# A change to a kernel

A Trainium2 kernel in raw Bass for eight cores. Each change is traced through the code before it is run; then its result is given, and at the end why.

## The inputs

From the reference program:

~~~python
kernel_name = 'mk_seq_preln_d1_jaxref_1024_ed0070'
def setup_inputs(seed: int = 0):
    np.random.seed(seed)
    _w = jnp.asarray
    def _L0_attn_setup():
        import jax, jax.numpy as jnp
        import numpy as np
        NUM_HEADS = 16
        USE_MASKING = True
        NEG_INF = -1000000000.0
        key = jax.random.key(seed)
        k1, k2 = jax.random.split(key)
        B, S, D = (2, 2048, 1024)
        x = jax.random.normal(k1, (B, S, D), dtype=jnp.float32)
        qkv_weights = jax.random.normal(k2, (D, 3 * D), dtype=jnp.float32) * (1.0 / np.sqrt(D))
        return {'x': x, 'qkv_weights': qkv_weights}
    _L0_attn_in = _L0_attn_setup()
    def _L0_ffn_setup():
        import jax, jax.numpy as jnp
        import numpy as np
        B, S, H = (2, 1024, 1024)
        DFF = 2048
        E = 8
        TOPK = 2
        def _expert_ffn(x, w1, b1, w2, b2, wg, bg, w3, b3):
            x1 = jnp.einsum('bsh,hf->bsf', x, w1) + b1
            x2 = jnp.einsum('bsh,hf->bsf', x, w2) + b2
            z = x1 * x2
            s = jax.nn.silu(jnp.einsum('bsf,fg->bsg', z, wg) + bg)
            return jnp.einsum('bsg,gh->bsh', s, w3) + b3
        key = jax.random.key(seed)
        ks = jax.random.split(key, 12)
        sc = 0.02
        return {'x': jax.random.normal(ks[0], (B, S, H), jnp.float32), 'gate_w': jax.random.normal(ks[1], (H, E), jnp.float32) * sc, 'gate_b': jnp.zeros((E,), jnp.float32), 'w1': jax.random.normal(ks[2], (E, H, DFF), jnp.float32) * sc, 'b1': jnp.zeros((E, DFF), jnp.float32), 'w2': jax.random.normal(ks[3], (E, H, DFF), jnp.float32) * sc, 'b2': jnp.zeros((E, DFF), jnp.float32), 'wg': jax.random.normal(ks[4], (E, DFF, DFF), jnp.float32) * sc, 'bg': jnp.zeros((E, DFF), jnp.float32), 'w3': jax.random.normal(ks[5], (E, DFF, H), jnp.float32) * sc, 'b3': jnp.zeros((E, H), jnp.float32)}
    _L0_ffn_in = _L0_ffn_setup()
    _d = {
        "L0_attn_x": _L0_attn_in["x"],
        "L0_attn_qkv_weights": _L0_attn_in["qkv_weights"],
        "L0_ffn_gate_w": _L0_ffn_in["gate_w"],
        "L0_ffn_gate_b": _L0_ffn_in["gate_b"],
        "L0_ffn_w1": _L0_ffn_in["w1"],
        "L0_ffn_b1": _L0_ffn_in["b1"],
        "L0_ffn_w2": _L0_ffn_in["w2"],
        "L0_ffn_b2": _L0_ffn_in["b2"],
        "L0_ffn_wg": _L0_ffn_in["wg"],
        "L0_ffn_bg": _L0_ffn_in["bg"],
        "L0_ffn_w3": _L0_ffn_in["w3"],
        "L0_ffn_b3": _L0_ffn_in["b3"],
    }
    _x0 = _d["L0_attn_x"]
    _d["L0_attn_x"] = jax.random.normal(jax.random.fold_in(jax.random.key(seed), 1), (4, 4096, 1024), dtype=_x0.dtype)
    del _x0
    return _d
~~~

## The kernel

This version passes the check below. Parts that the changes do not touch are left out, as marked.

~~~python
import numpy as np
import ml_dtypes
import collections
from contextlib import ExitStack
import concourse.bass as bass
import concourse.mybir as mybir
from concourse.bass_utils import run_bass_kernel_spmd
F32 = mybir.dt.float32
BF16 = mybir.dt.bfloat16
I32 = mybir.dt.int32
AF = mybir.ActivationFunctionType
ALU = mybir.AluOpType
AX = mybir.AxisListType
B, S, D = 4, 4096, 1024
NH, DH = 16, 64
E, DFF = 8, 2048
NT = 16
NT_SEQ = 32
HC = 8
FC = DFF // 128
GC = DFF // 128
NEG = -1.0e9
NHP = NH // 2
NPB = 6
PLAG = 3
def attention_order():
    ev = []
    def put(time, kind, hp, a, h=0, b=0):
        ev.append((time, len(ev), kind, hp, a, h, b))
# ... lines 30 to 62 left out
    order, ring, count = [], [None] * 3, collections.Counter()
    n = 0
    for _, _, kind, hp, a, h, b in ev:
        slot = before = None
# ... lines 67 to 74 left out
ORDER = attention_order()
TAKEN = {"K": "a_k", "Q": "a_q", "V": "v_v", "M": "v_m", "T": "v_t", "S": "a_p", "X": "v_x"}
TB = 256
NTT = TB // 128
CAP = 2048 // TB
NBLK = 4096 // TB + E - 1
NDYN = NBLK - E
NFIRST = 33
NCH = 20
CHUNK = 4096
CST = {}
_o = 0
for _n, _w in (("iota8", 8), ("kT", CAP), ("tri", 64), ("ib", NDYN), ("b1", E), ("icp", NCH), ("pcol", 1), ("slot", NBLK * NTT)):
    CST[_n] = (_o, _o + _w)
    _o += _w
NCST = _o
DX = D + 8
SEMS = (
# ... lines 93 to 100 left out
def build_program():
    nc = bass.Bass("TRN2", target_bir_lowering=False)
    din = {}
    din["x_seq"] = nc.dram_tensor("x_seq", [NT_SEQ, 128, D], F32, kind="ExternalInput").ap()
    din["wq"] = nc.dram_tensor("wq", [NHP * 128, D], F32, kind="ExternalInput").ap()
    din["wk"] = nc.dram_tensor("wk", [NHP // 2 * 128, 2 * D], F32, kind="ExternalInput").ap()
    din["wv"] = nc.dram_tensor("wv", [NHP // 2 * 128, 2 * D], F32, kind="ExternalInput").ap()
    din["gate_w"] = nc.dram_tensor("gate_w", [D, E], F32, kind="ExternalInput").ap()
    din["gate_b"] = nc.dram_tensor("gate_b", [1, E], F32, kind="ExternalInput").ap()
    din["wtab"] = nc.dram_tensor("wtab", [E * NCH * 128, CHUNK], F32, kind="ExternalInput").ap()
    din["btab"] = nc.dram_tensor("btab", [E * 128, 48], F32, kind="ExternalInput").ap()
    din["b3"] = nc.dram_tensor("b3", [E, D], F32, kind="ExternalInput").ap()
    din["cst"] = nc.dram_tensor("cst", [128, NCST], F32, kind="ExternalInput").ap()
    din["cbf"] = nc.dram_tensor("cbf", [128, 7 * 128], BF16, kind="ExternalInput").ap()
    din["ident_f"] = nc.dram_tensor("ident_f", [128, 128], F32, kind="ExternalInput").ap()
    out_hbm = nc.dram_tensor("out", [(NT + 1) * 128, D], F32, kind="ExternalOutput").ap()
    scr = {}
    scr["wq"] = nc.dram_tensor("scr_wq", [NHP * 128, D], BF16, kind="Internal").ap()
    scr["wk"] = nc.dram_tensor("scr_wk", [NHP // 2 * 128, 2 * D], BF16, kind="Internal").ap()
    scr["wv"] = nc.dram_tensor("scr_wv", [NHP // 2 * 128, 2 * D], BF16, kind="Internal").ap()
    scr["att"] = nc.dram_tensor("scr_att", [NT, 128, D], F32, kind="Internal").ap()
    scr["w"] = nc.dram_tensor("scr_w", [(E - 1) * NCH * 128, CHUNK], BF16, kind="Internal").ap()
    scr["b3"] = nc.dram_tensor("scr_b3", [E, D], BF16, kind="Internal").ap()
    scr["xd"] = nc.dram_tensor("scr_xd", [NBLK * TB, DX // 2], F32, kind="Internal").ap()
    with ExitStack() as ctx:
        sb = lambda n, s_, dt: ctx.enter_context(nc.sbuf_tensor(n, s_, dt))
        sm = {n: ctx.enter_context(nc.semaphore(n)) for n in SEMS}
        xst_sem = [ctx.enter_context(nc.semaphore(f"q_xst{j}")) for j in range(8)]
        wq_sem, wk_sem, wv_sem = (ctx.enter_context(nc.semaphore(f"q_w{j}")) for j in "qkv")
        qs_sem = [ctx.enter_context(nc.semaphore(f"q_qs{j}")) for j in range(2)]
        att_sem = [ctx.enter_context(nc.semaphore(f"q_att{j}")) for j in range(4)]
        xo_sem = [ctx.enter_context(nc.semaphore(f"q_xo{j}")) for j in range(NT // 4)]
        w_sem = [ctx.enter_context(nc.semaphore(f"g_w{c}")) for c in range(NCH)]
        ws_sem = [ctx.enter_context(nc.semaphore(f"q_ws{c}")) for c in range(NCH)]
        bs_sem = [ctx.enter_context(nc.semaphore(f"q_bs{j}")) for j in range(2)]
        b_sem = [ctx.enter_context(nc.semaphore(f"g_b{j}")) for j in range(2)]
        b3_sem = [ctx.enter_context(nc.semaphore(f"g_b3{j}")) for j in range(2)]
        y_sem = [ctx.enter_context(nc.semaphore(f"g_y{j}")) for j in range(NTT)]
# ... lines 139 to 153 left out
        asb = lambda n, s_, dt: actx.enter_context(nc.sbuf_tensor(n, s_, dt))
        aps = lambda n, s_, dt: actx.enter_context(nc.psum_tensor(n, s_, dt))
# ... lines 156 to 163 left out
        with ExitStack() as lctx:
            lsb = lambda n, s_, dt: lctx.enter_context(nc.sbuf_tensor(n, s_, dt))
# ... lines 166 to 170 left out
            psTR = [lctx.enter_context(nc.psum_tensor(f"psTR{j}", [128, 1024], BF16)) for j in range(4)]
        kT = [asb(f"kT{j}", [128, S], BF16) for j in range(4)]
# ... lines 173 to 176 left out
        att = [asb(f"att{j}", [128, 512], F32) for j in range(4)]
# ... lines 178 to 181 left out
        ring = [aps(f"ring{j}", [128, 1024], F32) for j in range(3)]
        acc = aps("acc", [128, 1024], F32)
        actx.close()
        with ExitStack() as l2ctx:
            l2sb = lambda n, s_, dt: l2ctx.enter_context(nc.sbuf_tensor(n, s_, dt))
            l2ps = lambda n, s_, dt: l2ctx.enter_context(nc.psum_tensor(n, s_, dt))
            junk2 = l2sb("junk2", [128, D], BF16)
            xn2 = l2sb("xn2", [128, NT * DX // 2], F32)
            xn2b = xn2[:, :].bitcast(BF16)
            xn2T = [l2sb(f"xn2T{j}", [128, HC * 128], BF16) for j in range(2)]
            x2 = l2sb("x2", [128, NT * D], F32)
            atl = [l2sb(f"atl{j}", [128, D], F32) for j in range(NT)]
            sm1 = l2sb("sm1", [128, NT], F32)
            sq1 = l2sb("sq1", [128, NT], F32)
            st2 = l2sb("st2", [128, 5 * NT], F32)
# ... lines 197 to 202 left out
            pos = l2sb("pos", [128, NT * E], F32)
            top = l2sb("top", [128, 4 * NT], F32)
            cmpk = l2sb("cmpk", [128, 64], F32)
            cmpb = l2sb("cmpb", [128, NDYN * E], F32)
            e8 = l2sb("e8", [128, 4 * E], F32)
            eb = l2sb("eb", [128, 2 * NDYN], F32)
            far = l2sb("far", [128, NT * E], F32)
            psT2 = [l2ps(f"psT2{j}", [128, 1024], BF16) for j in range(2)]
            psG = [l2ps(f"psG{j}", [128, 512], F32) for j in range(2)]
            psR = l2ps("psR", [128, 512], F32)
            psN = l2ps("psN", [128, 512], F32)
        fsb = lambda n, s_, dt: ctx.enter_context(nc.sbuf_tensor(n, s_, dt))
# ... lines 215 to 223 left out
        y_sb = fsb("y_sb", [128, NTT * D], F32)
        bias = [fsb(f"bias{j}", [128, 48], F32) for j in range(2)]
        b3r = [fsb(f"b3r{j}", [2, D], BF16) for j in range(2)]
        with ExitStack() as wctx:
            wbuf = [wctx.enter_context(nc.sbuf_tensor(f"wbuf{c}", [128, CHUNK], BF16)) for c in range(NCH)]
        psA1 = [ctx.enter_context(nc.psum_tensor(f"psA1{j}", [128, 512], F32)) for j in range(2)]
        psA2 = [ctx.enter_context(nc.psum_tensor(f"psA2{j}", [128, 512], F32)) for j in range(2)]
        psB = [ctx.enter_context(nc.psum_tensor(f"psB{j}", [128, 512], F32)) for j in range(2)]
        psC = [ctx.enter_context(nc.psum_tensor(f"psC{j}", [128, 512], F32)) for j in range(2)]
        def cc(name):
            return cst[:, CST[name][0]:CST[name][1]]
        def te(buf):
            return buf[:, :].rearrange("p (t e) -> p t e", e=E)
        def per_tile(ap):
            return ap.rearrange("p (t o) -> p t o", o=1).broadcast_to([128, NT, E])
        def per_expert(ap, n):
            return ap.rearrange("p (o e) -> p o e", o=1).broadcast_to([128, n, E])
        def sync_program(q):
# ... lines 242 to 248 left out
            def load_q(hp):
                q.dma_start(out=wq_sl[:, :], in_=scr["wq"][hp * 128:(hp + 1) * 128, :]).then_inc(wq_sem, 16)
            def load_k(p2):
                q.dma_start(out=wk_sl[:, :], in_=scr["wk"][p2 * 128:(p2 + 1) * 128, :]).then_inc(wk_sem, 16)
            def load_v(p2):
                q.dma_start(out=wv_sl[:, :], in_=scr["wv"][p2 * 128:(p2 + 1) * 128, :]).then_inc(wv_sem, 16)
            def swap_q(hp):
                q.wait_ge(sm["a_q"], 4 * (hp + 1))
                buf = qT[hp % 2]
                for k in range(2):
                    q.dma_start(out=buf[64 * k:64 * k + 64, 2048:4096],
                                in_=buf[64 - 64 * k:128 - 64 * k, 0:2048]).then_inc(qs_sem[hp % 2], 16)
            def store_att(hp):
                for g in range(4):
                    n = hp * 4 + g
                    q.wait_ge(sm["v_x"], 2 * n + 2)
                    q.dma_start(out=scr["att"][4 * g:4 * g + 4, :, hp * 128:(hp + 1) * 128].rearrange("a p d -> p a d"),
                                in_=att[n % 4][:, :].rearrange("p (a d) -> p a d", a=4)).then_inc(att_sem[n % 4], 16)
# ... lines 267 to 285 left out
                q.wait_ge(att_sem[j], 16 * NHP)
            for i in range(NT):
                q.dma_start(out=x2[:, i * D:(i + 1) * D], in_=din["x_seq"][2 * i]).then_inc(xo_sem[i // 4], 16)
                q.dma_start(out=atl[i][:, :], in_=scr["att"][i]).then_inc(xo_sem[i // 4], 16)
            for i in range(NT):
                q.wait_ge(sm["v_add"], i + 1)
                q.dma_start(out=out_hbm[i * 128:(i + 1) * 128, :], in_=x2[:, i * D:(i + 1) * D]).then_inc(sm["q_x2d"], 16)
            q.dma_start(out=out_hbm[NT * 128:, :], in_=x2[:, 0:D]).then_inc(sm["q_x2d"], 16)
            q.wait_ge(sm["g_xd"], 32 * 16)
            q.wait_ge(sm["q_x2d"], 16 * (NT + 1))
            def load_biases(e):
                q.dma_start(out=bias[e % 2][:, :], in_=din["btab"][e * 128:(e + 1) * 128, :]).then_inc(bs_sem[e % 2], 16)
                q.dma_start(out=b3r[e % 2][0:1, :], in_=scr["b3"][e:e + 1, :]).then_inc(bs_sem[e % 2], 16)
            def load_piece(e, c):
                q.wait_ge(sm["g_cast"], 16 * (5 * e + c // 4 + 2))
                r = (e * NCH + c) * 128
                q.dma_start(out=wbuf[c][:, :], in_=scr["w"][r:r + 128, :]).then_inc(ws_sem[c], 16)
            load_biases(0)
            for c in range(NCH):
                load_piece(0, c)
            for b in range(E - 1):
                if b + 1 < E:
                    if b:
                        q.wait_ge(sm["a_s"], GC * b)
                        q.wait_ge(sm["v_z"], FC * b)
                        q.wait_ge(sm["p_c"], 2 * NTT * b)
                    load_biases(b + 1)
                if b + 1 < E - 1:
                    for c in range(16):
                        if c < 8:
                            q.wait_ge(sm["p_a"], FC * b + 4 * (c // 2) + 4)
                        else:
                            q.wait_ge(sm["p_b"], GC * b + 2 * (c - 8) + 2)
                        load_piece(b + 1, c)
                if b + 1 < E - 1:
                    for hh in range(2):
                        for c in (16 + 2 * hh, 17 + 2 * hh):
                            q.wait_ge(sm["p_c"], 2 * NTT * b + NTT * (hh + 1))
                            load_piece(b + 1, c)
        def gpsimd_program(g):
            for buf, nm, sem in ((wk_sl, "wk", sm["g_wk0"]), (wq_sl, "wq", sm["g_wq0"]), (wv_sl, "wv", sm["g_wv0"])):
                g.dma_start(out=buf[:, :], in_=din[nm][0:128, :]).then_inc(sem, 16)
            g.dma_start(out=gb_sb[:, :], in_=din["gate_b"]).then_inc(sm["g_gate"], 16)
            g.dma_start(out=gw_sb[:, :].rearrange("p (c e) -> p c e", c=HC),
                        in_=din["gate_w"].rearrange("(c p) e -> p c e", p=128)).then_inc(sm["g_gate"], 16)
            g.memset(ones_sb[:, :], 1.0).then_inc(sm["g_ones"], 1)
            g.memset(zero_sb[:, 0:D // 2], 0.0).then_inc(sm["g_ones"], 1)
# ... lines 333 to 342 left out
            def cast(n):
                g.wait_ge(sm["g_cast"], 16 * (n + 1))
                g.dma_start(out=scr["w"][n * rows:(n + 1) * rows, :],
                            in_=din["wtab"][n * rows:(n + 1) * rows, :]).then_inc(sm["g_cast"], 16)
            def piece_free(b, c):
                if c < 8:
                    g.wait_ge(sm["p_a"], FC * (b - 1) + 4 * (c // 2) + 4)
                elif c < 16:
                    g.wait_ge(sm["p_b"], GC * (b - 1) + 2 * (c - 8) + 2)
                else:
                    g.wait_ge(sm["p_c"], 2 * NTT * (b - 1) + NTT * ((c - 16) // 2 + 1))
# ... lines 354 to 359 left out
            for i in range(NT):
                for dst in (dst1, dst2):
                    g.indirect_dma_start(out=scr["xd"], out_offset=bass.IndirectOffsetOnAxis(ap=dst[:, i:i + 1], axis=0),
                                         in_=xn2[:, i * DX // 2:(i + 1) * DX // 2], in_offset=None).then_inc(sm["g_xd"], 16)
            last_row = g.to_reg((E - 1) * NCH * 128 - 1)
            def add_rows(b):
                for tt in range(NTT):
                    if tt:
                        g.wait_ge(y_sem[tt - 1], 16 * (b + 1))
                    elif b:
                        g.wait_ge(y_sem[NTT - 1], 16 * b)
                    g.wait_ge(sm["v_y"], b * 2 * NTT + NTT + tt + 1)
                    g.indirect_dma_start(out=out_hbm,
                                         out_offset=bass.IndirectOffsetOnAxis(ap=trow[b % 2][:, tt:tt + 1], axis=0),
                                         in_=y_sb[:, tt * D:(tt + 1) * D], in_offset=None,
                                         compute_op=ALU.add).then_inc(y_sem[tt], 16)
            for b in range(E - 2):
                add_rows(b)
                if NFIRST + b < (E - 1) * NCH // 4:
                    cast(NFIRST + b)
            for c in range(NCH):
                piece_free(E - 1, c)
                r = ((E - 1) * NCH + c) * 128
                g.dma_start(out=wbuf[c][:, :], in_=din["wtab"][r:r + 128, :]).then_inc(w_sem[c], 16)
            add_rows(E - 2)
            g.wait_ge(sm["g_cast"], 16 * ((E - 1) * NCH // 4 + 1))
            for b in range(E, NBLK):
                j, d = b % 2, b - E
                g.wait_ge(sm["a_s"], GC * (b - 1))
                g.wait_ge(sm["v_z"], FC * (b - 1))
                g.wait_ge(sm["p_c"], 2 * NTT * (b - 1))
                g.indirect_dma_start(out=bias[j][:, :], out_offset=None, in_=din["btab"],
                                     in_offset=bass.IndirectOffsetOnAxis(ap=idxb[:, d:d + 1], axis=0)
                                     ).then_inc(b_sem[j], 16)
                g.indirect_dma_start(out=b3r[j][:, :], out_offset=None, in_=scr["b3"],
                                     in_offset=bass.IndirectOffsetOnAxis(ap=idx3[0:2, d:d + 1], axis=0)
                                     ).then_inc(b3_sem[j], 16)
                for c in range(NCH):
                    piece_free(b, c)
                    g.indirect_dma_start(out=wbuf[c][:, :], out_offset=None, in_=scr["w"],
                                         in_offset=bass.IndirectOffsetOnAxis(
                                             ap=idxw[:, d * NCH + c:d * NCH + c + 1], axis=0),
                                         bounds_check=last_row, oob_is_err=False
                                         ).then_inc(w_sem[c], 16)
                add_rows(b - 1)
            add_rows(NBLK - 1)
            for j in range(NTT):
                g.wait_ge(y_sem[j], 16 * NBLK)
        def tensor_program(t):
            t.wait_ge(sm["q_const"], 48)
# ... lines 410 to 545 left out
            def rows_back(b, tt):
                if tt == 0:
                    t.wait_ge(sm["q_xr"], 16 * (b + 1))
                if b >= 2:
                    t.wait_ge(sm["v_y"], (b - 1) * 2 * NTT)
                for hc in range(HC):
                    ins = t.transpose(psC[tt % 2][:, :].bitcast(BF16)[:, hc * 128:(hc + 1) * 128],
                                      xrowb[:, tt * DX + hc * 128: tt * DX + (hc + 1) * 128], ident_bf)
                ins.then_inc(sm["p_xt"], 1)
# ... lines 555 to 557 left out
            for b in range(NBLK):
                x = xT[b % 2]
                t.wait_ge(sm["v_xT2"], NTT * (b + 1))
                for f in range(FC):
                    j, m = f % 2, b * FC + f
                    if f % 4 == 0:
                        for c in (f // 2, f // 2 + 1):
                            t.wait_ge(ws_sem[c] if b < E - 1 else w_sem[c], 16 * (b + 1 if b < E - 1 else b + 2 - E))
                    if m >= 2:
                        t.wait_ge(sm["v_z"], m - 1)
                    for ps, wb in ((psA2, wbuf[f // 4 * 2 + 1]), (psA1, wbuf[f // 4 * 2])):
                        for hc in range(HC):
                            o = hc * 512 + (f % 4) * 128
                            ins = t.matmul(ps[j][:, 0:TB], wb[:, o:o + 128], x[:, hc * TB:(hc + 1) * TB],
                                           start=(hc == 0), stop=(hc == HC - 1))
                        ins.then_inc(sm["p_a2" if ps is psA2 else "p_a"], 1)
                for gc in range(GC):
                    j, m = gc % 2, b * GC + gc
                    if gc % 2 == 0:
                        c = 8 + gc // 2
                        t.wait_ge(ws_sem[c] if b < E - 1 else w_sem[c], 16 * (b + 1 if b < E - 1 else b + 2 - E))
                    if m >= 2:
                        t.wait_ge(sm["a_s"], m - 1)
                    for f in range(FC):
                        if gc == 0:
                            t.wait_ge(sm["v_z"], b * FC + f + 1)
                        o = f * 256 + (gc % 2) * 128
                        ins = t.matmul(psB[j][:, 0:TB], wbuf[8 + gc // 2][:, o:o + 128],
                                       z_sb[:, f * TB:(f + 1) * TB], start=(f == 0), stop=(f == FC - 1))
                    ins.then_inc(sm["p_b"], 1)
                    if b + 1 < NBLK and gc in (6, 9):
                        rows_back(b + 1, (gc - 6) // 3)
                if b + 1 < NBLK:
                    t.wait_ge(sm["v_xT2"], NTT * (b + 2))
                if b < E:
                    t.wait_ge(bs_sem[b % 2], 32 * (b // 2 + 1))
                else:
                    t.wait_ge(b3_sem[b % 2], 16 * ((b - E) // 2 + 1))
                for m in range(2 * NTT):
                    hh, tt = m // NTT, m % NTT
                    n = b * 2 * NTT + m
# ... lines 599 to 602 left out
                    for gc in range(GC):
                        if gc % 8 == 0:
                            c = 16 + hh * 2 + gc // 8
                            t.wait_ge(ws_sem[c] if b < E - 1 else w_sem[c], 16 * (b + 1 if b < E - 1 else b + 2 - E))
                        if m == 0:
                            t.wait_ge(sm["a_s"], b * GC + gc + 1)
                        ins = t.matmul(psC[m % 2][:, :], s_sb[:, gc * TB + tt * 128:gc * TB + (tt + 1) * 128],
                                       wbuf[16 + hh * 2 + gc // 8][:, (gc % 8) * 512:(gc % 8 + 1) * 512],
                                       start=False, stop=(gc == GC - 1))
                    ins.then_inc(sm["p_c"], 1)
        def vector_program(v):
            own = [0]
            def step(ins):
                ins.then_inc(sm["v_self"], 1)
                own[0] += 1
            def settle():
                v.wait_ge(sm["v_self"], own[0])
            v.wait_ge(sm["q_const"], 48)
            v.tensor_scalar(zero_sb[:, D // 2:D // 2 + 1], cc("pcol"), float(NT * 128), None,
                            ALU.add).then_inc(sm["v_tok"], 1)
# ... lines 623 to 635 left out
            def scales(n4):
                v.wait_ge(sm["a_sd"], n4 + 1)
                step(v.reciprocal(sd1[n4 % 2][:, 4:8], sd1[n4 % 2][:, 0:4]))
                settle()
                v.scalar_tensor_tensor(sd1[n4 % 2][:, 8:12],
                                       mv[n4 % 2][:, :].rearrange("p (k o) -> p k o", o=2)[:, :, 0], -1.0,
                                       sd1[n4 % 2][:, 4:8], ALU.mult, ALU.mult).then_inc(sm["v_nb"], 1)
# ... lines 643 to 656 left out
            for kind, hp, a, h, b, slot, before in ORDER:
# ... lines 658 to 698 left out
                elif kind == "X":
# ... lines 700 to 707 left out
                    v.tensor_tensor(att[n4 % 4][:, :].rearrange("p (t h f) -> p t h f", h=2, f=64)[:, :, h, :],
                                    p3[:, :, h * 64:h * 64 + 64],
                                    r4.rearrange("p (t o) -> p t o", o=1).broadcast_to([128, 4, 64]),
                                    ALU.mult).then_inc(sm["v_x"], 1)
            def residual(i4):
                v.wait_ge(xo_sem[i4], 8 * 16)
                for i in range(4 * i4, 4 * i4 + 4):
                    v.scalar_tensor_tensor(x2[:, i * D:(i + 1) * D], x2[:, i * D:(i + 1) * D], 1.0, atl[i][:, :],
                                           ALU.mult, ALU.add, accum_out=sm1[:, i:i + 1]).then_inc(sm["v_add"], 1)
            def col(k, i4):
                return st2[:, k * NT + 4 * i4:k * NT + 4 * i4 + 4]
            settle()
# ... lines 720 to 745 left out
            for src, mx, oh in ((lg, m1, oh1), (lg2, m2, oh2)):
# ... lines 747 to 750 left out
                step(v.scalar_tensor_tensor(te(cnd), te(oh), -8.0, per_expert(cc("iota8"), NT),
                                            ALU.mult, ALU.add))
# ... lines 753 to 757 left out
                if oh is oh1:
                    step(v.scalar_tensor_tensor(lg2[:, :], oh1[:, :], -1.0e30, lg[:, :], ALU.mult, ALU.add))
                    settle()
            v.tensor_tensor(ohs[:, :], oh1[:, :], oh2[:, :], ALU.add).then_inc(sm["v_oh"], 1)
            step(v.tensor_tensor(tw[:, 0:NT], m1, m2, ALU.subtract))
            v.tensor_tensor(tw[:, NT:2 * NT], m2, m1, ALU.subtract).then_inc(sm["v_top"], 1)
            v.wait_ge(sm["p_rank"], 1)
            cnt, more, cend, base = (e8[:, k * E:(k + 1) * E] for k in range(4))
            rank = psR[:, 0:NT * E].rearrange("p (t e) -> p t e", e=E)
            step(v.tensor_copy(cnt, psN[:, 0:E]))
            step(v.tensor_scalar(te(far), rank, float(TB), None, ALU.is_ge))
            step(v.tensor_tensor(te(pos), rank, per_expert(cc("b1"), NT), ALU.add))
            settle()
            step(v.tensor_tensor(cmpk[:, 0:E * CAP].rearrange("p (e k) -> p e k", k=CAP),
                                 cnt.rearrange("p (e o) -> p e o", o=1).broadcast_to([128, E, CAP]),
                                 cc("kT").rearrange("p (o k) -> p o k", o=1).broadcast_to([128, E, CAP]),
                                 ALU.is_gt))
            settle()
            step(v.tensor_reduce(more, cmpk[:, 0:E * CAP].rearrange("p (e k) -> p e k", k=CAP), AX.X, ALU.add))
            settle()
            step(v.tensor_tensor(cmpk[:, 0:64].rearrange("p (e k) -> p e k", k=E), per_expert(more, E),
                                 cc("tri").rearrange("p (e k) -> p e k", k=E), ALU.mult))
            settle()
            step(v.tensor_reduce(cend, cmpk[:, 0:64].rearrange("p (e k) -> p e k", k=E), AX.X, ALU.add))
            settle()
            step(v.tensor_tensor(base, cend, more, ALU.subtract))
            step(v.tensor_tensor(te(cmpb),
                                 cc("ib").rearrange("p (b o) -> p b o", o=1).broadcast_to([128, NDYN, E]),
                                 per_expert(cend, NDYN), ALU.is_ge))
            settle()
            step(v.tensor_scalar(base, base, float(TB), float((E - 1) * TB), ALU.mult, ALU.add))
            step(v.tensor_reduce(eb[:, 0:NDYN], te(cmpb), AX.X, ALU.add))
            settle()
            step(v.tensor_tensor(base, base, cc("b1"), ALU.subtract))
            step(v.tensor_scalar(eb[:, 0:NDYN], eb[:, 0:NDYN], -1.0, float(E - 1), ALU.mult, ALU.add))
            settle()
            step(v.tensor_scalar(eb[:, 0:NDYN], eb[:, 0:NDYN], 0.0, None, ALU.max))
            settle()
            step(v.tensor_tensor(te(far), te(far), per_expert(base, NT), ALU.mult))
            settle()
            step(v.tensor_tensor(pos[:, :], pos[:, :], far[:, :], ALU.add))
            settle()
            step(v.tensor_tensor(cnd[:, :], pos[:, :], oh1[:, :], ALU.mult))
            step(v.tensor_tensor(lg2[:, :], pos[:, :], oh2[:, :], ALU.mult))
            step(v.tensor_scalar(idxb[:, :], eb[:, 0:NDYN], 128.0, cc("pcol"), ALU.mult, ALU.add))
            step(v.tensor_copy(idx3[:, :], eb[:, 0:NDYN]))
            step(v.tensor_scalar(eb[:, NDYN:2 * NDYN], eb[:, 0:NDYN], float(NCH * 128), None, ALU.mult))
            step(v.tensor_tensor(cmpb[:, 1:NDYN], eb[:, 1:NDYN], eb[:, 0:NDYN - 1], ALU.is_equal))
            step(v.tensor_scalar(cmpb[:, 0:1], eb[:, 0:1], float(E - 1), None, ALU.is_equal))
            settle()
            step(v.scalar_tensor_tensor(eb[:, NDYN:2 * NDYN], cmpb[:, 0:NDYN], float(2 * E * NCH * 128),
                                        eb[:, NDYN:2 * NDYN], ALU.mult, ALU.add))
# ... lines 810 to 822 left out
            step(v.tensor_copy(ext[:, :, D // 2], cc("icp")[:, 0:NT]))
# ... lines 824 to 828 left out
            def rows_kept(b, tt):
                v.wait_ge(sm["p_xt"], b * NTT + tt + 1)
                v.tensor_copy(xT[b % 2][:, :].rearrange("p (c q2) -> p c q2", c=HC)[:, :, tt * 128:(tt + 1) * 128],
                              psC[tt % 2][:, :].bitcast(BF16).rearrange("p (c q2) -> p c q2", c=HC)
                              ).then_inc(sm["v_xT2"], 1)
# ... lines 834 to 850 left out
            for tt in range(NTT):
                rows_kept(0, tt)
            for b in range(NBLK):
                if b < E:
                    v.wait_ge(bs_sem[b % 2], 32 * (b // 2 + 1))
                else:
                    v.wait_ge(b_sem[b % 2], 16 * ((b - E) // 2 + 1))
                for f in range(FC):
                    m = b * FC + f
                    v.wait_ge(sm["p_a"], m + 1)
                    v.wait_ge(sm["a_x2"], m + 1)
                    v.scalar_tensor_tensor(z_sb[:, f * TB:(f + 1) * TB], psA1[f % 2][:, 0:TB],
                                           bias[b % 2][:, f:f + 1], x2t[f % 2][:, :],
                                           ALU.add, ALU.mult).then_inc(sm["v_z"], 1)
                if b + 1 < NBLK:
                    weights_kept(b + 1)
# ... lines 867 to 876 left out
        def scalar_program(a):
            def roots(n4, buf):
                a.wait_ge(sm["v_var"], n4 + 1)
                a.activation(buf, buf, AF.Sqrt).then_inc(sm["a_sd"], 1)
# ... lines 881 to 930 left out
            def squares(i4):
                for i in range(4 * i4, 4 * i4 + 4):
                    a.wait_ge(sm["v_add"], i + 1)
                    if i:
                        a.wait_ge(sm["a_sq"], i)
                    a.activation(junk2[:, :], x2[:, i * D:(i + 1) * D], AF.Square,
                                 accum_out=sq1[:, i:i + 1]).then_inc(sm["a_sq"], 1)
# ... lines 938 to 949 left out
            def load_rows(b):
                a.dma_start(out=xrow[:, :].rearrange("p (t d) -> p t d", t=NTT),
                            in_=scr["xd"][b * TB:(b + 1) * TB, :].rearrange("(t p) d -> p t d", p=128)
                            ).then_inc(sm["q_xr"], 16)
            a.wait_ge(sm["v_idx"], 1)
            a.wait_ge(sm["g_xd"], 32 * 16)
            a.wait_ge(sm["q_x2d"], 16 * (NT + 1))
            load_rows(0)
            for b in range(NBLK):
                bs = bias[b % 2]
                if b < E:
                    a.wait_ge(bs_sem[b % 2], 32 * (b // 2 + 1))
                else:
                    a.wait_ge(b_sem[b % 2], 16 * ((b - E) // 2 + 1))
                for f in range(FC):
                    m = b * FC + f
                    a.wait_ge(sm["p_a2"], m + 1)
                    if m >= 2:
                        a.wait_ge(sm["v_z"], m - 1)
                    a.activation(x2t[f % 2][:, :], psA2[f % 2][:, 0:TB], AF.Identity,
                                 bias=bs[:, 16 + f:17 + f]).then_inc(sm["a_x2"], 1)
# ... lines 971 to 988 left out
_CACHE = {}
def _get_program():
    if "nc" not in _CACHE:
        _CACHE["nc"] = build_program()
    return _CACHE["nc"]
def kernel(**inputs):
# ... lines 995 to 1006 left out
    wtab = np.empty((E, NCH, 128, CHUNK), np.float32)
    for n, nm in ((0, "w1"), (1, "w2")):
# ... lines 1009 to 1011 left out
    btab = np.empty((E, 128, 48), np.float32)
    for n, nm in ((0, "b1"), (1, "b2"), (2, "bg")):
        btab[:, :, n * 16:(n + 1) * 16] = arr(nm).reshape(E, 16, 128).transpose(0, 2, 1)
    cst = np.empty((128, NCST), np.float32)
    for nm, val in (("iota8", np.arange(E)), ("kT", TB * (1 + np.arange(CAP))), ("tri", np.triu(np.ones((E, E))).reshape(-1)),
                    ("ib", np.arange(NDYN)), ("b1", TB * np.arange(E)), ("icp", None), ("pcol", np.arange(128)[:, None]),
                    ("slot", 128 * np.arange(NBLK * NTT)[None, :] + np.arange(128)[:, None])):
        if nm == "icp":
            val = 128 * np.arange(NCH)[None, :] + np.arange(128)[:, None]
# ... lines 1021 to 1062 left out
~~~

## The check

Each version is built for the chip and then run in the instruction-level simulator with its race detector on. The run must end, and the outputs must be finite and agree with the reference within bounds. A version can fail by a data race, a semaphore race, a deadlock, NaN or inf, wrong values, a read of memory that it has not written, or a refusal by the build. The simulator fills memory that was never written with NaN and refuses most reads of bytes that still belong to an earlier tile.

## Change 1, to the kernel above

~~~diff
--- before.py
+++ after.py
@@ -78,13 +78,15 @@
 NTT = TB // 128
 CAP = 2048 // TB
 NBLK = 4096 // TB + E - 1
-NDYN = NBLK - E
-NFIRST = 33
+NDYN = NBLK - 1
+NFIRST = 35
 NCH = 20
 CHUNK = 4096
+NPRE = 8
+NAL = 6
 CST = {}
 _o = 0
-for _n, _w in (("iota8", 8), ("kT", CAP), ("tri", 64), ("ib", NDYN), ("b1", E), ("icp", NCH), ("pcol", 1), ("slot", NBLK * NTT)):
+for _n, _w in (("iota8", 8), ("kT", CAP), ("tri", 64), ("ib", NDYN), ("icp", NCH), ("pcol", 1), ("slot", NBLK * NTT)):
     CST[_n] = (_o, _o + _w)
     _o += _w
 NCST = _o
@@ -119,7 +121,7 @@
     scr["wk"] = nc.dram_tensor("scr_wk", [NHP // 2 * 128, 2 * D], BF16, kind="Internal").ap()
     scr["wv"] = nc.dram_tensor("scr_wv", [NHP // 2 * 128, 2 * D], BF16, kind="Internal").ap()
     scr["att"] = nc.dram_tensor("scr_att", [NT, 128, D], F32, kind="Internal").ap()
-    scr["w"] = nc.dram_tensor("scr_w", [(E - 1) * NCH * 128, CHUNK], BF16, kind="Internal").ap()
+    scr["w"] = nc.dram_tensor("scr_w", [E * NCH * 128, CHUNK], BF16, kind="Internal").ap()
     scr["b3"] = nc.dram_tensor("scr_b3", [E, D], BF16, kind="Internal").ap()
     scr["xd"] = nc.dram_tensor("scr_xd", [NBLK * TB, DX // 2], F32, kind="Internal").ap()
     with ExitStack() as ctx:
@@ -130,9 +132,10 @@
         qs_sem = [ctx.enter_context(nc.semaphore(f"q_qs{j}")) for j in range(2)]
         att_sem = [ctx.enter_context(nc.semaphore(f"q_att{j}")) for j in range(4)]
         xo_sem = [ctx.enter_context(nc.semaphore(f"q_xo{j}")) for j in range(NT // 4)]
+        xl_sem = [ctx.enter_context(nc.semaphore(f"q_xl{j}")) for j in range(NAL)]
         w_sem = [ctx.enter_context(nc.semaphore(f"g_w{c}")) for c in range(NCH)]
         ws_sem = [ctx.enter_context(nc.semaphore(f"q_ws{c}")) for c in range(NCH)]
-        bs_sem = [ctx.enter_context(nc.semaphore(f"q_bs{j}")) for j in range(2)]
+        bs_sem = ctx.enter_context(nc.semaphore("q_bs"))
         b_sem = [ctx.enter_context(nc.semaphore(f"g_b{j}")) for j in range(2)]
         b3_sem = [ctx.enter_context(nc.semaphore(f"g_b3{j}")) for j in range(2)]
         y_sem = [ctx.enter_context(nc.semaphore(f"g_y{j}")) for j in range(NTT)]
@@ -182,6 +185,7 @@
         ring = [aps(f"ring{j}", [128, 1024], F32) for j in range(3)]
         acc = aps("acc", [128, 1024], F32)
         actx.close()
+        wbuf = [ctx.enter_context(nc.sbuf_tensor(f"wbuf{c}", [128, CHUNK], BF16)) for c in range(NPRE)]
         with ExitStack() as l2ctx:
             l2sb = lambda n, s_, dt: l2ctx.enter_context(nc.sbuf_tensor(n, s_, dt))
             l2ps = lambda n, s_, dt: l2ctx.enter_context(nc.psum_tensor(n, s_, dt))
@@ -190,7 +194,7 @@
             xn2b = xn2[:, :].bitcast(BF16)
             xn2T = [l2sb(f"xn2T{j}", [128, HC * 128], BF16) for j in range(2)]
             x2 = l2sb("x2", [128, NT * D], F32)
-            atl = [l2sb(f"atl{j}", [128, D], F32) for j in range(NT)]
+            atl = [l2sb(f"atl{j}", [128, D], F32) for j in range(NAL)]
             sm1 = l2sb("sm1", [128, NT], F32)
             sq1 = l2sb("sq1", [128, NT], F32)
             st2 = l2sb("st2", [128, 5 * NT], F32)
@@ -206,7 +210,6 @@
             cmpb = l2sb("cmpb", [128, NDYN * E], F32)
             e8 = l2sb("e8", [128, 4 * E], F32)
             eb = l2sb("eb", [128, 2 * NDYN], F32)
-            far = l2sb("far", [128, NT * E], F32)
             psT2 = [l2ps(f"psT2{j}", [128, 1024], BF16) for j in range(2)]
             psG = [l2ps(f"psG{j}", [128, 512], F32) for j in range(2)]
             psR = l2ps("psR", [128, 512], F32)
@@ -224,8 +227,7 @@
         y_sb = fsb("y_sb", [128, NTT * D], F32)
         bias = [fsb(f"bias{j}", [128, 48], F32) for j in range(2)]
         b3r = [fsb(f"b3r{j}", [2, D], BF16) for j in range(2)]
-        with ExitStack() as wctx:
-            wbuf = [wctx.enter_context(nc.sbuf_tensor(f"wbuf{c}", [128, CHUNK], BF16)) for c in range(NCH)]
+        wbuf += [fsb(f"wbuf{c}", [128, CHUNK], BF16) for c in range(NPRE, NCH)]
         psA1 = [ctx.enter_context(nc.psum_tensor(f"psA1{j}", [128, 512], F32)) for j in range(2)]
         psA2 = [ctx.enter_context(nc.psum_tensor(f"psA2{j}", [128, 512], F32)) for j in range(2)]
         psB = [ctx.enter_context(nc.psum_tensor(f"psB{j}", [128, 512], F32)) for j in range(2)]
@@ -286,42 +288,24 @@
                 q.wait_ge(att_sem[j], 16 * NHP)
             for i in range(NT):
                 q.dma_start(out=x2[:, i * D:(i + 1) * D], in_=din["x_seq"][2 * i]).then_inc(xo_sem[i // 4], 16)
-                q.dma_start(out=atl[i][:, :], in_=scr["att"][i]).then_inc(xo_sem[i // 4], 16)
+                if i >= NAL:
+                    q.wait_ge(sm["v_add"], i - NAL + 1)
+                q.dma_start(out=atl[i % NAL][:, :], in_=scr["att"][i]).then_inc(xl_sem[i % NAL], 16)
+            def load_piece(c):
+                q.wait_ge(sm["g_cast"], 16 * (c // 4 + 2))
+                q.dma_start(out=wbuf[c][:, :], in_=scr["w"][c * 128:(c + 1) * 128, :]).then_inc(ws_sem[c], 16)
+            for c in range(NPRE):
+                load_piece(c)
             for i in range(NT):
                 q.wait_ge(sm["v_add"], i + 1)
                 q.dma_start(out=out_hbm[i * 128:(i + 1) * 128, :], in_=x2[:, i * D:(i + 1) * D]).then_inc(sm["q_x2d"], 16)
             q.dma_start(out=out_hbm[NT * 128:, :], in_=x2[:, 0:D]).then_inc(sm["q_x2d"], 16)
             q.wait_ge(sm["g_xd"], 32 * 16)
             q.wait_ge(sm["q_x2d"], 16 * (NT + 1))
-            def load_biases(e):
-                q.dma_start(out=bias[e % 2][:, :], in_=din["btab"][e * 128:(e + 1) * 128, :]).then_inc(bs_sem[e % 2], 16)
-                q.dma_start(out=b3r[e % 2][0:1, :], in_=scr["b3"][e:e + 1, :]).then_inc(bs_sem[e % 2], 16)
-            def load_piece(e, c):
-                q.wait_ge(sm["g_cast"], 16 * (5 * e + c // 4 + 2))
-                r = (e * NCH + c) * 128
-                q.dma_start(out=wbuf[c][:, :], in_=scr["w"][r:r + 128, :]).then_inc(ws_sem[c], 16)
-            load_biases(0)
-            for c in range(NCH):
-                load_piece(0, c)
-            for b in range(E - 1):
-                if b + 1 < E:
-                    if b:
-                        q.wait_ge(sm["a_s"], GC * b)
-                        q.wait_ge(sm["v_z"], FC * b)
-                        q.wait_ge(sm["p_c"], 2 * NTT * b)
-                    load_biases(b + 1)
-                if b + 1 < E - 1:
-                    for c in range(16):
-                        if c < 8:
-                            q.wait_ge(sm["p_a"], FC * b + 4 * (c // 2) + 4)
-                        else:
-                            q.wait_ge(sm["p_b"], GC * b + 2 * (c - 8) + 2)
-                        load_piece(b + 1, c)
-                if b + 1 < E - 1:
-                    for hh in range(2):
-                        for c in (16 + 2 * hh, 17 + 2 * hh):
-                            q.wait_ge(sm["p_c"], 2 * NTT * b + NTT * (hh + 1))
-                            load_piece(b + 1, c)
+            q.dma_start(out=bias[0][:, :], in_=din["btab"][0:128, :]).then_inc(bs_sem, 16)
+            q.dma_start(out=b3r[0][0:1, :], in_=scr["b3"][0:1, :]).then_inc(bs_sem, 16)
+            for c in range(NPRE, NCH):
+                load_piece(c)
         def gpsimd_program(g):
             for buf, nm, sem in ((wk_sl, "wk", sm["g_wk0"]), (wq_sl, "wq", sm["g_wq0"]), (wv_sl, "wv", sm["g_wv0"])):
                 g.dma_start(out=buf[:, :], in_=din[nm][0:128, :]).then_inc(sem, 16)
@@ -361,7 +345,7 @@
                 for dst in (dst1, dst2):
                     g.indirect_dma_start(out=scr["xd"], out_offset=bass.IndirectOffsetOnAxis(ap=dst[:, i:i + 1], axis=0),
                                          in_=xn2[:, i * DX // 2:(i + 1) * DX // 2], in_offset=None).then_inc(sm["g_xd"], 16)
-            last_row = g.to_reg((E - 1) * NCH * 128 - 1)
+            last_row = g.to_reg(E * NCH * 128 - 1)
             def add_rows(b):
                 for tt in range(NTT):
                     if tt:
@@ -373,18 +357,8 @@
                                          out_offset=bass.IndirectOffsetOnAxis(ap=trow[b % 2][:, tt:tt + 1], axis=0),
                                          in_=y_sb[:, tt * D:(tt + 1) * D], in_offset=None,
                                          compute_op=ALU.add).then_inc(y_sem[tt], 16)
-            for b in range(E - 2):
-                add_rows(b)
-                if NFIRST + b < (E - 1) * NCH // 4:
-                    cast(NFIRST + b)
-            for c in range(NCH):
-                piece_free(E - 1, c)
-                r = ((E - 1) * NCH + c) * 128
-                g.dma_start(out=wbuf[c][:, :], in_=din["wtab"][r:r + 128, :]).then_inc(w_sem[c], 16)
-            add_rows(E - 2)
-            g.wait_ge(sm["g_cast"], 16 * ((E - 1) * NCH // 4 + 1))
-            for b in range(E, NBLK):
-                j, d = b % 2, b - E
+            for b in range(1, NBLK):
+                j, d = b % 2, b - 1
                 g.wait_ge(sm["a_s"], GC * (b - 1))
                 g.wait_ge(sm["v_z"], FC * (b - 1))
                 g.wait_ge(sm["p_c"], 2 * NTT * (b - 1))
@@ -394,6 +368,7 @@
                 g.indirect_dma_start(out=b3r[j][:, :], out_offset=None, in_=scr["b3"],
                                      in_offset=bass.IndirectOffsetOnAxis(ap=idx3[0:2, d:d + 1], axis=0)
                                      ).then_inc(b3_sem[j], 16)
+                g.wait_ge(sm["g_cast"], 16 * (5 * min(b, E - 1) + 6))
                 for c in range(NCH):
                     piece_free(b, c)
                     g.indirect_dma_start(out=wbuf[c][:, :], out_offset=None, in_=scr["w"],
@@ -402,6 +377,8 @@
                                          bounds_check=last_row, oob_is_err=False
                                          ).then_inc(w_sem[c], 16)
                 add_rows(b - 1)
+                if NFIRST + b - 1 < E * NCH // 4:
+                    cast(NFIRST + b - 1)
             add_rows(NBLK - 1)
             for j in range(NTT):
                 g.wait_ge(y_sem[j], 16 * NBLK)
@@ -562,7 +539,7 @@
                     j, m = f % 2, b * FC + f
                     if f % 4 == 0:
                         for c in (f // 2, f // 2 + 1):
-                            t.wait_ge(ws_sem[c] if b < E - 1 else w_sem[c], 16 * (b + 1 if b < E - 1 else b + 2 - E))
+                            t.wait_ge(w_sem[c] if b else ws_sem[c], 16 * max(1, b))
                     if m >= 2:
                         t.wait_ge(sm["v_z"], m - 1)
                     for ps, wb in ((psA2, wbuf[f // 4 * 2 + 1]), (psA1, wbuf[f // 4 * 2])):
@@ -575,7 +552,7 @@
                     j, m = gc % 2, b * GC + gc
                     if gc % 2 == 0:
                         c = 8 + gc // 2
-                        t.wait_ge(ws_sem[c] if b < E - 1 else w_sem[c], 16 * (b + 1 if b < E - 1 else b + 2 - E))
+                        t.wait_ge(w_sem[c] if b else ws_sem[c], 16 * max(1, b))
                     if m >= 2:
                         t.wait_ge(sm["a_s"], m - 1)
                     for f in range(FC):
@@ -589,10 +566,10 @@
                         rows_back(b + 1, (gc - 6) // 3)
                 if b + 1 < NBLK:
                     t.wait_ge(sm["v_xT2"], NTT * (b + 2))
-                if b < E:
-                    t.wait_ge(bs_sem[b % 2], 32 * (b // 2 + 1))
+                if b == 0:
+                    t.wait_ge(bs_sem, 32)
                 else:
-                    t.wait_ge(b3_sem[b % 2], 16 * ((b - E) // 2 + 1))
+                    t.wait_ge(b3_sem[b % 2], 16 * ((b + 1) // 2))
                 for m in range(2 * NTT):
                     hh, tt = m // NTT, m % NTT
                     n = b * 2 * NTT + m
@@ -603,7 +580,7 @@
                     for gc in range(GC):
                         if gc % 8 == 0:
                             c = 16 + hh * 2 + gc // 8
-                            t.wait_ge(ws_sem[c] if b < E - 1 else w_sem[c], 16 * (b + 1 if b < E - 1 else b + 2 - E))
+                            t.wait_ge(w_sem[c] if b else ws_sem[c], 16 * max(1, b))
                         if m == 0:
                             t.wait_ge(sm["a_s"], b * GC + gc + 1)
                         ins = t.matmul(psC[m % 2][:, :], s_sb[:, gc * TB + tt * 128:gc * TB + (tt + 1) * 128],
@@ -710,9 +687,10 @@
                                     r4.rearrange("p (t o) -> p t o", o=1).broadcast_to([128, 4, 64]),
                                     ALU.mult).then_inc(sm["v_x"], 1)
             def residual(i4):
-                v.wait_ge(xo_sem[i4], 8 * 16)
+                v.wait_ge(xo_sem[i4], 4 * 16)
                 for i in range(4 * i4, 4 * i4 + 4):
-                    v.scalar_tensor_tensor(x2[:, i * D:(i + 1) * D], x2[:, i * D:(i + 1) * D], 1.0, atl[i][:, :],
+                    v.wait_ge(xl_sem[i % NAL], 16 * (i // NAL + 1))
+                    v.scalar_tensor_tensor(x2[:, i * D:(i + 1) * D], x2[:, i * D:(i + 1) * D], 1.0, atl[i % NAL][:, :],
                                            ALU.mult, ALU.add, accum_out=sm1[:, i:i + 1]).then_inc(sm["v_add"], 1)
             def col(k, i4):
                 return st2[:, k * NT + 4 * i4:k * NT + 4 * i4 + 4]
@@ -762,40 +740,32 @@
             step(v.tensor_tensor(tw[:, 0:NT], m1, m2, ALU.subtract))
             v.tensor_tensor(tw[:, NT:2 * NT], m2, m1, ALU.subtract).then_inc(sm["v_top"], 1)
             v.wait_ge(sm["p_rank"], 1)
-            cnt, more, cend, base = (e8[:, k * E:(k + 1) * E] for k in range(4))
-            rank = psR[:, 0:NT * E].rearrange("p (t e) -> p t e", e=E)
+            cnt, nblk, cend, base = (e8[:, k * E:(k + 1) * E] for k in range(4))
             step(v.tensor_copy(cnt, psN[:, 0:E]))
-            step(v.tensor_scalar(te(far), rank, float(TB), None, ALU.is_ge))
-            step(v.tensor_tensor(te(pos), rank, per_expert(cc("b1"), NT), ALU.add))
             settle()
             step(v.tensor_tensor(cmpk[:, 0:E * CAP].rearrange("p (e k) -> p e k", k=CAP),
                                  cnt.rearrange("p (e o) -> p e o", o=1).broadcast_to([128, E, CAP]),
                                  cc("kT").rearrange("p (o k) -> p o k", o=1).broadcast_to([128, E, CAP]),
                                  ALU.is_gt))
             settle()
-            step(v.tensor_reduce(more, cmpk[:, 0:E * CAP].rearrange("p (e k) -> p e k", k=CAP), AX.X, ALU.add))
-            settle()
-            step(v.tensor_tensor(cmpk[:, 0:64].rearrange("p (e k) -> p e k", k=E), per_expert(more, E),
+            step(v.tensor_reduce(nblk, cmpk[:, 0:E * CAP].rearrange("p (e k) -> p e k", k=CAP), AX.X, ALU.add))
+            settle()
+            step(v.tensor_tensor(cmpk[:, 0:64].rearrange("p (e k) -> p e k", k=E), per_expert(nblk, E),
                                  cc("tri").rearrange("p (e k) -> p e k", k=E), ALU.mult))
             settle()
             step(v.tensor_reduce(cend, cmpk[:, 0:64].rearrange("p (e k) -> p e k", k=E), AX.X, ALU.add))
             settle()
-            step(v.tensor_tensor(base, cend, more, ALU.subtract))
+            step(v.tensor_tensor(base, cend, nblk, ALU.subtract))
             step(v.tensor_tensor(te(cmpb),
                                  cc("ib").rearrange("p (b o) -> p b o", o=1).broadcast_to([128, NDYN, E]),
                                  per_expert(cend, NDYN), ALU.is_ge))
             settle()
-            step(v.tensor_scalar(base, base, float(TB), float((E - 1) * TB), ALU.mult, ALU.add))
+            step(v.tensor_scalar(base, base, float(TB), None, ALU.mult))
             step(v.tensor_reduce(eb[:, 0:NDYN], te(cmpb), AX.X, ALU.add))
             settle()
-            step(v.tensor_tensor(base, base, cc("b1"), ALU.subtract))
-            step(v.tensor_scalar(eb[:, 0:NDYN], eb[:, 0:NDYN], -1.0, float(E - 1), ALU.mult, ALU.add))
-            settle()
-            step(v.tensor_scalar(eb[:, 0:NDYN], eb[:, 0:NDYN], 0.0, None, ALU.max))
-            settle()
-            step(v.tensor_tensor(te(far), te(far), per_expert(base, NT), ALU.mult))
-            settle()
-            step(v.tensor_tensor(pos[:, :], pos[:, :], far[:, :], ALU.add))
+            step(v.tensor_tensor(te(pos), psR[:, 0:NT * E].rearrange("p (t e) -> p t e", e=E),
+                                 per_expert(base, NT), ALU.add))
+            step(v.tensor_scalar(eb[:, 0:NDYN], eb[:, 0:NDYN], float(E - 1), None, ALU.min))
             settle()
             step(v.tensor_tensor(cnd[:, :], pos[:, :], oh1[:, :], ALU.mult))
             step(v.tensor_tensor(lg2[:, :], pos[:, :], oh2[:, :], ALU.mult))
@@ -803,7 +773,7 @@
             step(v.tensor_copy(idx3[:, :], eb[:, 0:NDYN]))
             step(v.tensor_scalar(eb[:, NDYN:2 * NDYN], eb[:, 0:NDYN], float(NCH * 128), None, ALU.mult))
             step(v.tensor_tensor(cmpb[:, 1:NDYN], eb[:, 1:NDYN], eb[:, 0:NDYN - 1], ALU.is_equal))
-            step(v.tensor_scalar(cmpb[:, 0:1], eb[:, 0:1], float(E - 1), None, ALU.is_equal))
+            step(v.tensor_scalar(cmpb[:, 0:1], eb[:, 0:1], 0.0, None, ALU.is_equal))
             settle()
             step(v.scalar_tensor_tensor(eb[:, NDYN:2 * NDYN], cmpb[:, 0:NDYN], float(2 * E * NCH * 128),
                                         eb[:, NDYN:2 * NDYN], ALU.mult, ALU.add))
@@ -851,10 +821,10 @@
             for tt in range(NTT):
                 rows_kept(0, tt)
             for b in range(NBLK):
-                if b < E:
-                    v.wait_ge(bs_sem[b % 2], 32 * (b // 2 + 1))
+                if b == 0:
+                    v.wait_ge(bs_sem, 32)
                 else:
-                    v.wait_ge(b_sem[b % 2], 16 * ((b - E) // 2 + 1))
+                    v.wait_ge(b_sem[b % 2], 16 * ((b + 1) // 2))
                 for f in range(FC):
                     m = b * FC + f
                     v.wait_ge(sm["p_a"], m + 1)
@@ -957,10 +927,10 @@
             load_rows(0)
             for b in range(NBLK):
                 bs = bias[b % 2]
-                if b < E:
-                    a.wait_ge(bs_sem[b % 2], 32 * (b // 2 + 1))
+                if b == 0:
+                    a.wait_ge(bs_sem, 32)
                 else:
-                    a.wait_ge(b_sem[b % 2], 16 * ((b - E) // 2 + 1))
+                    a.wait_ge(b_sem[b % 2], 16 * ((b + 1) // 2))
                 for f in range(FC):
                     m = b * FC + f
                     a.wait_ge(sm["p_a2"], m + 1)
@@ -1013,8 +983,8 @@
     for n, nm in ((0, "b1"), (1, "b2"), (2, "bg")):
         btab[:, :, n * 16:(n + 1) * 16] = arr(nm).reshape(E, 16, 128).transpose(0, 2, 1)
     cst = np.empty((128, NCST), np.float32)
-    for nm, val in (("iota8", np.arange(E)), ("kT", TB * (1 + np.arange(CAP))), ("tri", np.triu(np.ones((E, E))).reshape(-1)),
-                    ("ib", np.arange(NDYN)), ("b1", TB * np.arange(E)), ("icp", None), ("pcol", np.arange(128)[:, None]),
+    for nm, val in (("iota8", np.arange(E)), ("kT", np.r_[-1.0, TB * np.arange(1, CAP)]), ("tri", np.triu(np.ones((E, E))).reshape(-1)),
+                    ("ib", 1 + np.arange(NDYN)), ("icp", None), ("pcol", np.arange(128)[:, None]),
                     ("slot", 128 * np.arange(NBLK * NTT)[None, :] + np.arange(128)[:, None])):
         if nm == "icp":
             val = 128 * np.arange(NCH)[None, :] + np.arange(128)[:, None]
~~~

### Trace

1. Hunks in order.
   - Constants: `NDYN` 15 to 22, `NFIRST` 33 to 35, new `NPRE = 8` and `NAL = 6`; `b1` leaves `CST`.
   - `scr["w"]` grows to all 8 experts.
   - Semaphores: `xl_sem[6]` is new and `bs_sem` becomes a single semaphore.
   - Allocation: `wbuf[0..7]` move ahead of `l2ctx`, `wbuf[8..19]` stay after it, `atl` drops from 16 to 6, `far` goes.
   - sync: `atl` is a ring of 6, eight pieces load early, and only block 0 is loaded statically.
   - gpsimd: the dynamic loop starts at block 1, has a `g_cast` wait, and does later casts inside the loop.
   - tensor, vector, scalar: new wait counts.
   - vector routing: new `base`, `eb`, `pos`, and first compare against 0.
   - host: new `kT` and `ib`; `tri` is still `np.triu(np.ones((E, E))).reshape(-1)`.

2. Space. Eight `wbuf` add 64 KiB beside `l2ctx`, while `atl` gives back 40 KiB and `far` 512 bytes. `cmpb`, `eb` and the constants change by hundreds of bytes. The named l2 tiles reach roughly 64 + 2 + 32.25 + 4 + 64 + 24 = about 190 KiB plus small ones. The persistent tiles on left-out lines stop an exact total.

3. `atl` ring. Does the sync queue stall on itself? For i=6 the wait is `v_add >= 1`; tile 0 needs `xo_sem[0] >= 64` (x2 loads 0 to 3, already issued) and `xl_sem[0] >= 16`. For i=10 the wait is 5; tile 4 needs x2 loads 4 to 7, issued. For i=15 the wait is 10; tile 9 needs x2 loads 8 to 11, issued. Tile 12 reads slot 0 and waits 16*3 on `xl_sem[0]`; its load follows `v_add >= 7`, so increments on one slot are never in flight together. This closes.

4. Early pieces. `wbuf[0..7]` take bytes of the closed attention stack. The loads follow the `att_sem` waits of `16 * NHP`, and each of those stores waited on `v_x`, hence on the attention reads behind it. `load_piece(0)` waits `g_cast` 32 and `load_piece(7)` waits 48, the same counts as before for expert 0. No conflict is seen.

5. Casts. The count is 40 for eight experts. With `NFIRST = 35`, blocks 1 to 5 issue casts 35 to 39. Block 1 waits 16*11 = 176 (10 expert casts plus the first increment); block 6 waits 16*36 = 576, met by casts 0 to 34; block 7 waits 16*41 = 656, met after cast 39, issued at block 5. No wait precedes its own cast. This relies on block b using an expert no higher than b, so each expert needs at least one block.

6. Block counts. `kT` is now -1, 256, ..., 1792. A count of 0 gives 1, 256 gives 1, 257 gives 2, 2048 gives 8. The sum is at most 23, which equals `NBLK`, zero counts included. The 22 dynamic indices are 1 to 22, matching `d = b - 1`. Closed.

7. Wait counts. Block 1 waits `b_sem[1]` 16*1, block 2 `b_sem[0]` 16*1, block 3 `b_sem[1]` 16*2, block 22 `b_sem[0]` 16*11. These match one gather per block on parity j. Pieces: block b waits `w_sem[c] >= 16 * b`, with gathers starting at block 1; block 0 uses `ws_sem[c] >= 16`. `piece_free(b, c)` holds each overwrite until block b-1 has read the piece. Consistent.

8. Is the first dynamic gather held back from the l2 bytes? At b=1 its `a_s`, `v_z` and `p_c` thresholds are all 0. The old static load of `bias[1]` stood behind `g_xd` and `q_x2d` waits on sync. The new gather writes `bias[1]` and `b3r[1]`, which share addresses with l2 tiles, possibly with `x2` still being read by the store to `out_hbm`. The gpsimd lines before the scatters are partly left out, as are buffer sizes that place `bias`. This remains a possible race, not a shown one.

9. Routing, by hand. The product is `cmpk[e][k] = nblk[k] * tri[e][k]`, because `per_expert(nblk, E)` repeats the vector along the outer axis. `np.triu` flattened by rows has 1 where k >= e. The reduction over the inner axis gives `cend[e] = sum of nblk[k] for k >= e`: a sum from the top. Then `base[e] = cend[e] - nblk[e]` covers experts above e.

10. Does that agree with the old code? There `eb` became `7 - count`, and the first dynamic compare was against `E - 1`. Expert 7 came first after static block 7, so sums from the top were right there. The count against `tri` resolves: the passing code wanted the descending order.

11. New code. `base[7] = 0`, so expert 7's rows are placed at `pos = rank + 0`, in block 0. Expert 0 gets `256 * sum(nblk[1..7])`, the last blocks. But sync loads block 0 with `scr["w"][c * 128:...]`, `btab[0:128]` and `b3[0:1]`: expert 0. With nblk = 2 for all, `cend` is 16, 14, ..., 2. At ib=1 the count of `cend <= 1` is 0, so `eb` is 0; at ib=2 it is 1; at ib=14 it is 7. The blocks hold experts 7, 7, 6, 6, ..., 0, 0, while the weights are 0, 0, 1, 1, ..., 7, 7. The removed line with `-1.0` and `float(E - 1)` was what reversed the count, and only a `min` replaces it.

12. Does anything turn it back? `pos` feeds `cnd` and `lg2` for the row slots, while `idxw`, `idxb` and `idx3` follow `eb`; the printed `base` and `eb` disagree in direction, and `cst["tri"]` on the host is not changed. Every expert index stays in range (eb is 0 to 7), every piece read is loaded, so values stay finite. With weights of scale 0.02 and widths of 1024 and 2048, the expert output is around a tenth or two beside a residual near one, well above bf16 rounding.

13. Weighing. The wrong expert for nearly every block is certain on every schedule. The unguarded first bias gather of step 8 is only possible, resting on unseen lines; if it is real, the race detector would speak first. The forecast is finite but wrong values.

Verdict before the run: it gives wrong values (chance of passing: 3 in 100).

### Result

The version failed with a data race.

~~~text
RaceCondition: Single-core race (core 0)
WRITE(b3r1) without proper synchronization with prior op READ(x2) that updates q_x2d to 272, but this WRITE only waited on q_x2d >= 0. Both are SDMA packets (numbered per (queue, engine) ring, over the whole run, in the order their producers registered them): prior is packets on HWDGE queue of SP (qSPDynamicHW) engines 0,1,2,3,4,5,6,7,8,9,10,11,12,13,14,15 (#152 on engine 0); current is packets on SWDGE queue 0 (qPoolDynamic) engines 0,1,2,3,4,5,6,7,8,9,10,11,12,13,14,15 (#77 on engine 0): different DMA queues, and nothing but a waited semaphore orders packets across queues. Remedy: wait the e [cut]
Prior Instruction I-316 :  SP DMACopy out=[dt.float32@out_set+2097152:[[1024, 128], [1, 1024]]] in=[dt.float32@x2_set:[[16384, 128], [1, 1024]]] queue=qSPDynamicHW mode=Copy oob_is_err=True cce_op=AluOpType.bypass single_packet=False ant_dge_precooked=True  update:S[q_x2d]+=16
Current Instruction I-511 :  PL DMACopy out=[dt.bfloat16@b3r1_set:[[1024, 2], [1, 1024]]] in=[dt.bfloat16@scr_b3_set:[[1024, 8], [1, 1024]], dt.int32@idx3_set:[[22, 2], [1, 1]], R[Pool_last_index]] queue=qPoolDynamic mode=Copy oob_is_err=True cce_op=AluOpType.bypass single_packet=False ant_dge_precooked=False  update:S[g_b31]+=16
~~~

## Trying a fix

Step 8 found the reported race: at b=1 the Pool gather into b3r[1] (I-511) meets only zero thresholds, while SP's dummy-row store I-316 reads x2 and ends q_x2d at 16*(NT+1) = 272. Step 11's descending order is a second fault, repaired through tri. The scatters still reading xn2 are guarded alike.

~~~diff
--- before.py
+++ after.py
@@ -358,4 +358,6 @@
                                          in_=y_sb[:, tt * D:(tt + 1) * D], in_offset=None,
                                          compute_op=ALU.add).then_inc(y_sem[tt], 16)
+            g.wait_ge(sm["g_xd"], 32 * 16)
+            g.wait_ge(sm["q_x2d"], 16 * (NT + 1))
             for b in range(1, NBLK):
                 j, d = b % 2, b - 1
@@ -984,5 +986,5 @@
         btab[:, :, n * 16:(n + 1) * 16] = arr(nm).reshape(E, 16, 128).transpose(0, 2, 1)
     cst = np.empty((128, NCST), np.float32)
-    for nm, val in (("iota8", np.arange(E)), ("kT", np.r_[-1.0, TB * np.arange(1, CAP)]), ("tri", np.triu(np.ones((E, E))).reshape(-1)),
+    for nm, val in (("iota8", np.arange(E)), ("kT", np.r_[-1.0, TB * np.arange(1, CAP)]), ("tri", np.tril(np.ones((E, E))).reshape(-1)),
                     ("ib", 1 + np.arange(NDYN)), ("icp", None), ("pcol", np.arange(128)[:, None]),
                     ("slot", 128 * np.arange(NBLK * NTT)[None, :] + np.arange(128)[:, None])):
~~~

Both waits stand before every dynamic gather. The 32 scatters are issued by then and the 17 stores need no gather, so no cycle forms. With np.tril, cend sums upward: base[0] is 0 and eb rises from expert 0, matching the static load and the cast counts. Space is unchanged. The left-out weights_kept and index lines, and how the detector treats gathers of scr["w"] beside later casts, remain the risk. Chance of passing: 80 in 100.

The patched version passed the check.

The pass confirms that the waits and `np.tril` together suffice; neither hunk was run alone, and the patched version was not run on a chip. The waits cure the reported race and stay within the change. What they give up is any overlap of block 1's first gathers with the scatters and the `x2` stores. No run isolates the `g_xd` wait.

## Why change 1 failed

The deciding rule stands in the message and in the Trainium skill's DMA page: only a waited completion semaphore orders DMAs across queues. Before the change, sync wrote `b3r[1]` in `load_biases(1)`, behind its own waits. Pool's first act after the scatters was `add_rows(0)`, whose `v_y >= 3` follows from block 0's compute behind scalar's `q_x2d` wait. A chip could therefore store gathered bytes into `out`; how often is not run.

The second fault's rule: the order in which `base` lays out the experts' rows must be the order in which `eb` names their weights.

The trace in hindsight. Step 8 found the fault, then closed with "a possible race, not a shown one", and step 13 ranked it below wrong values. That ranking rested on what was not printed: a wait before the scatters, or sizes that keep the buffers apart.

The printed code argued against an unseen wait. Scalar and sync each wait explicitly for `g_xd` and `q_x2d` before writing into the reused region; gpsimd, newly made a first writer, got no such lines, and no wait above 0 stands between its scatters and the gather. Step 8 also did not name the removed `add_rows(0)`, which had held Pool back. A race is reported when the access occurs, so it precedes any comparison of outputs.

The second fault, steps 9 to 12, follows from the code. The failing version's wrong values were not seen, because the race came first; the patched version has `np.tril` and its outputs agree with the reference.

In the patched version the piece gathers of blocks 1 to 6 still name the whole of `scr["w"]` while expert 7's casts, 35 to 39, are yet to be issued or in flight. Step 5 counted the waits for the rows actually used and did not ask about the source as written; the run shows that the check accepts it.

To carry over. When a change moves the first write of a reused SBUF region to another engine's queue, evaluate that engine's waits and explicit drains at the first trip and require that they imply, directly or through other semaphores, the completion of every access, by DMA or by an engine, that still uses the old bytes. A wait held by another queue protects nothing unless a semaphore carries it over.
